# A change to a kernel

A Trainium2 kernel in raw Bass. Each change is traced through the code before it is run; then its result is given, and at the end why.

## The inputs

From the reference program:

~~~python
kernel_name = 'mk_macaron_d1_jaxref_r8_591c04'
~~~

The reference program's inputs, by name, type and shape:

~~~text
L0_attn_x: float32 [4, 512, 128]
L0_attn_Wa: float32 [128, 16]
L0_attn_ba: float32 [16]
L0_attn_We: float32 [128, 16]
L0_attn_be: float32 [16]
L0_attn_Wi: float32 [128, 128]
L0_attn_Wo: float32 [128, 128]
L0_attn_Wv: float32 [128, 128]
L0_attn_Wout: float32 [128, 128]
L0_attn_chi: float32 [16]
L0_attn_beta_p: float32 [16]
L0_attn_iv_p: float32 [16]
L0_attn_ov_p: float32 [16]
L0_ffn_gate_w: float32 [128, 8]
L0_ffn_Wg: float32 [8, 128, 256]
L0_ffn_Wu: float32 [8, 128, 256]
L0_ffn_Wd: float32 [8, 256, 128]
~~~

## The kernel

This version passes the check below. Parts that the changes do not touch are left out, as marked.

~~~python
import math
from contextlib import ExitStack
import concourse.bass as bass
from concourse import mybir
P = 128
F32 = mybir.dt.float32
F32R = mybir.dt.float32r
F16 = mybir.dt.float16
BF16 = mybir.dt.bfloat16
U32 = mybir.dt.uint32
I32 = mybir.dt.int32
ALU = mybir.AluOpType
ACT = mybir.ActivationFunctionType
AX = mybir.AxisListType
LOWEST = -3.0e38
LN_EPS = 1e-5
SUM_EPS = 1e-8
class Steps:
    def __init__(self, eng, sem, turn=0, per=0):
        self.eng, self.sem, self.before, self.n, self.per = eng, sem, turn * per, 0, per
    def did(self, ins):
        self.n += 1
        ins.then_inc(self.sem, 1)
    def settle(self):
        self.eng.wait_ge(self.sem, self.before + self.n)
    def end_turn(self):
        assert self.n == self.per, (self.n, self.per)
def macaron_block(nc, x_in, Wa, ba, We, be, Wi, Wo, Wv, Wout, chi, beta_p, iv_p, ov_p, gate_w, Wg, Wu, Wd, out):
    B, S, D = x_in.shape
    H = Wa.shape[1]
    DH = D // H
    E, _, I = Wg.shape
    K = max(1, int(S / E * 2))
    C = S // P
    CL = C // 2
    T = B * C
    BE = B * E
    MI = I // P
    G = 4
    HG = H // G
    PARTS = 4
    ROWS = PARTS * DH
    TILE = P // 2
    MAX_ROW = TILE - 1
    PAIRS = HG // 2
    VW = 32
    SCORE_SCALE = 1.0 / math.sqrt(DH)
    assert D == P and K == P and S == 512 and DH == 8 and H == 16 and MI == 2 and E == 8 and BE == 32
    with ExitStack() as ctx:
        def sb(name, shape, dt=F32):
            return ctx.enter_context(nc.sbuf_tensor(name, shape, dt))
        def sem(name):
            return ctx.enter_context(nc.semaphore(name))
# ... lines 54 to 58 left out
        earlier = sb("earlier", [P, P], F16)
# ... lines 60 to 139 left out
        parts_dram = nc.dram_tensor("parts_dram", [2, B, H, DH, PARTS, S], F32, kind="Internal").ap()
        k_rows_dram = nc.dram_tensor("k_rows_dram", [TILE - ROWS, G * PAIRS * S], F32, kind="Internal").ap()
        ps = ctx.enter_context(nc.psum_tensor("ps", [P, 8, 512], F32))
# ... lines 143 to 152 left out
        def by(n, name):
            return [sem(f"{name}{i}") for i in range(n)]
        dve_norm, var_ready, std_ready = by(3, "dve_norm"), by(3, "var_ready"), by(3, "std_ready")
        xn_ready, xn_turned, xnT_ready = by(3, "xn_ready"), by(3, "xn_turned"), by(3, "xnT_ready")
# ... lines 157 to 173 left out
        scatter_ready = by(2, "scatter_ready")
        scatter_done = by(2, "scatter_done")
        scattered, moeT_ready = by(2, "scattered"), by(2, "moeT_ready")
        moe_turned, x_added = by(2, "moe_turned"), by(2, "x_added")
        qk_projected, qk_hi_ready, qk_lo_ready = sem("qk_projected"), sem("qk_hi_ready"), sem("qk_lo_ready")
        hi_stored, lo_stored = ([by(2, f"{name}_stored{u}_") for u in range(2)] for name in ("hi", "lo"))
        vae_projected, vae_ready = sem("vae_projected"), sem("vae_ready")
        gate_exp_ready, gate_one_ready, gates_ready = sem("gate_exp_ready"), sem("gate_one_ready"), sem("gates_ready")
        swap_ready, wout_swapped, dve_rot, act_rot, rot_ready = (
            sem("swap_ready"), sem("wout_swapped"), sem("dve_rot"), sem("act_rot"), sem("rot_ready"))
        stacks_loaded, max_rows_loaded = by(G, "stacks_loaded"), by(G, "max_rows_loaded")
        max_scores_ready = sem("max_scores_ready")
        max_taken = sem("max_taken")
        max_turned, max_rows_ready = sem("max_turned"), sem("max_rows_ready")
        scores_ready = sem("scores_ready")
        probs_ready = sem("probs_ready")
        probs_used = sem("probs_used")
        values_ready = sem("values_ready")
        heads_copied = sem("heads_copied")
        heads_turned = sem("heads_turned")
        dve_heads = sem("dve_heads")
        heads_normed = sem("heads_normed")
        combined_turned, combinedT_ready = sem("combined_turned"), sem("combinedT_ready")
        attention_out, x_attended = sem("attention_out"), sem("x_attended")
        RING = 3
        head_starts = [(hidden_ready[l], MI) for l in range(2)] + [(weighted_ready[l], 1) for l in range(2)] + [
            (scatter_done[l], 2) for l in range(2)] + [
            (max_taken, RING), (scores_ready, 1), (probs_ready, RING), (probs_used, C), (heads_copied, 1),
            (heads_turned, 2), (heads_normed, 1)]
        MAX_UNITS = HG * C
        EXP_UNITS = C * HG
        STACK_DMAS = 2 * 2 * 16
        def ring_bank(step, u):
            return (MAX_UNITS * step + u) % RING
        def max_unit(u):
            return u // HG, (u + 1) % HG
        def ring_wait(n, step, u, first_step):
            return n * MAX_UNITS + (u + 1 + (RING - 1 if step == first_step and u == 0 else 0))
        TURN_BANK, OUT_BANK = (0, 0, 0, 4), (1, 1, 1, 5)
        HEADS_AT, TURN_AT = 3, 4
        NORM_AT = 9
        def after(i, o, per, more=0):
            return i * (2 * per) + (per * o + more)
        def pick_bank(n):
            return 2 + 2 * (n % 3)
        block = ctx.enter_context(nc.Block())
        @block.sync
        def _(sp):
            for b in range(B):
                sp.dma_start(x[:, b * C:(b + 1) * C, :], x_in[b].rearrange("(c p) d -> p c d", p=P)).then_inc(x_loaded[b], 16)
            sp.dma_start(gate_sb[:], gate_w).then_inc(gate_loaded, 16)
            def load_expert(l, e, u):
                sp.dma_start(w_gu[:, u:u + 1, 0, :], Wg.rearrange("e d i -> d e i")[:, bass.ds(e, 1), :]).then_inc(expert_loaded[l][u], 16)
                sp.dma_start(w_gu[:, u:u + 1, 1, :], Wu.rearrange("e d i -> d e i")[:, bass.ds(e, 1), :]).then_inc(expert_loaded[l][u], 16)
                sp.dma_start(wd_sb[:, u:u + 1], Wd.rearrange("e (m p) d -> p e m d", p=P)[:, bass.ds(e, 1)]).then_inc(expert_loaded[l][u], 16)
            load_expert(0, 0, 0)
            load_expert(0, 1, 1)
            for dst, src in ((wi_sb[:], Wi), (wo_sb[:], Wo), (wvae_sb[:, 0:D], Wv), (wvae_sb[:, D:D + H], Wa),
                             (wvae_sb[:, D + H:], We), (wout_sb[:], Wout),
                             (bias_row[:, D:D + H], ba.rearrange("(a h) -> a h", a=1).broadcast_to([P, H])),
                             (bias_row[:, D + H:], be.rearrange("(a h) -> a h", a=1).broadcast_to([P, H]))):
                sp.dma_start(dst, src).then_inc(attn_weights_loaded, 16)
            for n, param in enumerate((beta_p, iv_p, ov_p, chi)):
                each_row = param.rearrange("(h r a) -> h r a", r=1, a=1).broadcast_to([H, DH, 1])
                sp.dma_start(head_params[:, n:n + 1], each_row).then_inc(attn_weights_loaded, 16)
            sp.wait_ge(consts_made, 7)
            quarter_rows = k_rows_dram.rearrange("r (q n t) -> (r q) n t", q=4, t=S // 2)
            sp.dma_start(quarter_rows, zeros[:].bitcast(F32).unsqueeze(1).broadcast_to([P, 4, S // 2])).then_inc(k_rows_stored, 16)
            sp.wait_ge(k_rows_stored, 16)
            sp.wait_ge(ones_row_made, 1)
            sp.dma_start(k_rows_dram[TILE - ROWS - 1:TILE - ROWS].rearrange("r (a t) -> r a t", t=64),
                         ones_row[:].unsqueeze(1).broadcast_to([1, G * PAIRS * S // 64, 64])).then_inc(k_rows_stored, 16)
            def load_experts(l):
                with sp.Fori(1, E // 2) as i:
                    for u in range(2):
                        sp.wait_ge(down_done[l], 2 * i + (u - 1))
                        load_expert(l, 2 * i + u, u)
            load_experts(0)
            def store_parts(b):
                for half, (parts, ready, stored) in enumerate(((part_hi, qk_hi_ready, hi_stored), (part_lo, qk_lo_ready, lo_stored))):
                    for qk in range(2):
                        blocks = parts_dram[qk, b].rearrange("h d (m n) t -> m n (h d) t", m=2)
                        sp.wait_ge(ready, 2 * b + qk + 1)
                        twice = blocks[half] if qk == 0 else blocks[:, half]
                        sp.dma_start(twice.rearrange("n r t -> r n t"),
                                     parts[:, b % 2, qk, :].bitcast(F32).unsqueeze(1).broadcast_to([P, 2, S])).then_inc(stored[b % 2][qk], 16)
            def load_stacks(b, g):
                for qk, stack in enumerate((q_stack, k_stack)):
                    rows = parts_dram[qk].rearrange("b (g pp jj) d a t -> g jj b (d a) pp t", g=G, pp=PAIRS)
                    for jj in range(2):
                        sp.dma_start(stack[TILE * jj:TILE * jj + ROWS, g].bitcast(F32),
                                     rows[g, jj, bass.ds(b, 1)].squeeze(0)).then_inc(stacks_loaded[g], 16)
            def load_max_rows(n, g):
                sp.wait_ge(max_rows_ready, n + 1)
                for jj in range(2):
                    row = q_stack[TILE * jj + MAX_ROW:TILE * jj + TILE, g]
                    sp.dma_start(row.bitcast(F32).rearrange("r pp (c t) -> r (pp c) t", c=C),
                                 max_rows[2 * C * jj:2 * C * (jj + 1), g % 2, :].bitcast(F32)).then_inc(max_rows_loaded[g], 16)
# ... lines 272 to 309 left out
        def _(pool):
# ... lines 311 to 332 left out
            def attention_constants():
                nc.gpsimd.memset(bias_row[:, 0:D], 0.0).then_inc(pool_consts, 1)
                nc.gpsimd.memset(v_ext[:], 0.0).then_inc(pool_consts, 1)
                pool.wait_ge(pool_consts, 4)
                nc.gpsimd.memset(v_ext[:, :, :, :, DH + 1:DH + 2], 1.0).then_inc(attention_consts, 1)
            def halves(l):
                for b in range(B):
                    t = slice(b * C, (b + 1) * C)
                    pool.wait_ge(xn_ready[2 * l], C * (b + 1))
                    nc.gpsimd.tensor_copy(xn_hi[:, t], xn[:, t]).then_inc(pool_halves[l], 1)
                    pool.wait_ge(pool_halves[l], b + 1)
                    nc.gpsimd.tensor_tensor(xn_lo[:, t], xn[:, t], xn_hi[:, t], ALU.subtract).then_inc(halves_ready[l], 1)
            def affinity_parts(l):
# ... lines 346 to 349 left out
                sources = (aff, rest[:, 0], rest[:, 1])
                done = 0
                for n in range(3):
                    for cl in range(CL):
                        last = nc.gpsimd.tensor_copy(parts[:, cl, :, :, 2 + n], sources[n][:, cl])
                        last.then_inc(pool_facts[l] if n < 2 else facts_ready[l], 1)
                    if n < 2:
                        done += CL
                        pool.wait_ge(pool_facts[l], done)
                        for cl in range(CL):
                            nc.gpsimd.tensor_tensor(rest[:, n, cl], sources[n][:, cl], parts[:, cl, :, :, 2 + n], ALU.subtract).then_inc(pool_facts[l], 1)
                        done += CL
                        pool.wait_ge(pool_facts[l], done)
            def split_weights(l):
                def split(i, o):
                    u = o % 2
                    pool.wait_ge(w_hi_ready[l], after(i, o, 1, 1))
                    nc.gpsimd.tensor_tensor(w_lo[:, u].rearrange("p k i -> p (k i)"), w_gu[:, u].rearrange("p k i -> p (k i)"),
                                            w_hi[:, u].rearrange("p k i -> p (k i)").bitcast(F32), ALU.subtract).then_inc(w_lo_ready[l], 1)
                split(0, 0)
                split(0, 1)
                with pool.Fori(0, E // 2 - 1) as i:
                    for o in (2, 3):
                        split(i, o)
# ... lines 374 to 379 left out
            def extend_values(b):
                for g in range(G):
                    if not isinstance(b, int):
                        pool.wait_ge(probs_used, b * (C * G) + (C * (g - G) + 2 * C))
                    heads = slice(g * HG, (g + 1) * HG)
                    ex = expression[:, bass.ds(b * C, C), heads].unsqueeze(3)
                    v = vae[:, bass.ds(b * C, C), g * HG * DH:(g + 1) * HG * DH].rearrange("p c (j d) -> p c j d", d=DH)
                    nc.gpsimd.tensor_tensor(v_ext[:, g, :, :, 0:DH], v, ex.broadcast_to([P, C, HG, DH]), ALU.mult).then_inc(values_ready, 1)
                    nc.gpsimd.tensor_copy(v_ext[:, g, :, :, DH:DH + 1], ex).then_inc(values_ready, 1)
# ... lines 389 to 395 left out
        def _(act):
            def root(n, b):
                t = slice(b * C, (b + 1) * C)
                act.wait_ge(var_ready[n], C * (b + 1))
                nc.scalar.activation(std[:, t], mean_var[:, t, 1], ACT.Sqrt, bias=norm_eps[:]).then_inc(std_ready[n], 1)
            def copy_xnT(n, b):
                act.wait_ge(xn_turned[n], b + 1)
                nc.scalar.copy(xnT[:, b, :], ps[:, b, :]).then_inc(xnT_ready[n], 1)
            def rotation():
                act.wait_ge(attn_weights_loaded, 16 * 12)
                nc.scalar.activation(hp[:, 0:3], head_params[:, 0:3], ACT.Exp, scale=-1.0).then_inc(act_rot, 1)
                nc.scalar.activation(hp[:, 3:4], head_params[:, 3:4], ACT.Tanh).then_inc(act_rot, 1)
                act.wait_ge(rot_ready, 1)
                nc.scalar.activation(hp[:, 10:12], hp[:, 8:10], ACT.Sin).then_inc(act_rot, 1)
            def round_weights(l, i, o):
                u = o % 2
                act.wait_ge(expert_loaded[l][u], 48 * i + 48 * (o // 2) + 48)
                if o > 1:
                    act.wait_ge(gate_up_done[l], after(i, o, 2 * MI, -2 * MI))
                nc.scalar.copy(w_hi[:, u].rearrange("p k i -> p (k i)"), w_gu[:, u].rearrange("p k i -> p (k i)")).then_inc(w_hi_ready[l], 1)
            def route(l):
# ... lines 417 to 422 left out
                for n in range(2 * B):
                    b, first = n // 2, 4 * (n % 2)
                    act.wait_ge(gathered[l], n + 1)
                    for k, picked in enumerate((picked_hi, picked_lo)):
                        nc.scalar.copy(picked[:, first:first + 4, b, :],
                                       ps[:, pick_bank(n) + k, :].rearrange("p (e s) -> p e s", e=4)).then_inc(picked_ready[l], 1)
            def experts(l):
                def silus(i, o):
                    for m in range(MI):
                        act.wait_ge(gate_up_done[l], after(i, o, 2 * MI, 2 * m + 1))
                        act.wait_ge(hidden_ready[l], after(i, o, MI, m + 1))
                        nc.scalar.activation(silu[:, m, :], ps[:, 4 + 2 * m, :], ACT.Silu).then_inc(silu_ready[l], 1)
                def copy_down(i, o):
                    act.wait_ge(down_done[l], after(i, o, 1, 1))
                    nc.scalar.copy(down_out[:], ps[:, 6, :]).then_inc(down_copied[l], 1)
# ... lines 438 to 457 left out
            def copy_qk_hi(b):
                for qk in range(2):
                    act.wait_ge(qk_projected, 2 * b + qk + 1)
                    if b >= 2:
                        act.wait_ge(hi_stored[b % 2][qk], 16 * (b // 2))
                    nc.scalar.copy(part_hi[:, b % 2, qk, :], ps[:, 4 + qk, :]).then_inc(qk_hi_ready, 1)
            def copy_max_rows(n, slot):
                act.wait_ge(max_turned, n + 1)
                nc.scalar.copy(max_rows[:, slot, :], ps[0:HG * C, 7, 0:P]).then_inc(max_rows_ready, 1)
            root(1, 0)
            copy_xnT(1, 0)
            root(1, 1)
            copy_qk_hi(0)
            root(1, 2)
            copy_xnT(1, 1)
            copy_xnT(1, 2)
            root(1, 3)
            copy_qk_hi(1)
            copy_xnT(1, 3)
            copy_qk_hi(2)
            copy_qk_hi(3)
            copy_max_rows(0, 0)
            act.wait_ge(vae_ready, T // 2)
            nc.scalar.activation(gate_exp, vae[:, :, D:], ACT.Exp, scale=-1.0).then_inc(gate_exp_ready, 1)
            def copy_heads(n, slot):
                act.wait_ge(probs_used, n * C + 2 * C)
                act.wait_ge(heads_turned, n + 1)
                nc.scalar.copy(heads_out[:, slot, :], ps[:, 6, :]).then_inc(heads_copied, 1)
            def attend(b, step, has_before, has_next):
                n, g = b * G + step, step % G
                for u in range(EXP_UNITS):
                    act.wait_ge(scores_ready, n * EXP_UNITS + (u + 2))
                    if u % HG == 0:
                        act.wait_ge(probs_used, n * C + (u // HG + 1))
                    nc.scalar.activation(probs[:, u // HG, u % HG, :], ps[:, RING + ring_bank(step, u), :],
                                         ACT.Exp, scale=SCORE_SCALE).then_inc(probs_ready, 1)
                    if u == 2 and has_next:
                        copy_max_rows(n + 1, (g + 1) % 2)
                    if u == HEADS_AT and has_before:
                        copy_heads(n - 1, (g - 1) % 2)
            attend(0, 0, False, True)
            with act.Fori(0, B - 1) as b:
                for step in range(1, G + 1):
                    attend(b, step, True, True)
            for step in range(1, G):
                attend(B - 1, step, True, step < G - 1)
            for b in range(B - 1):
                root(2, b)
            copy_heads(B * G - 1, 1)
            copy_xnT(2, 0)
            copy_xnT(2, 1)
            root(2, B - 1)
            copy_xnT(2, 2)
            copy_xnT(2, 3)
            route(1)
            experts(1)
        @block.vector
        def _(dve):
            def norm_stats(n, b, steps):
                tiles = range(b * C, (b + 1) * C)
                for t in tiles:
                    steps.did(nc.vector.bn_stats(out=stats[:, t, :], in_=x[:, t, :]))
                steps.settle()
                for t in tiles:
                    nc.vector.bn_aggr(out=mean_var[:, t, :], in_=stats[:, t, :]).then_inc(var_ready[n], 1)
            def norm_apply(n, b, steps):
                t0 = slice(b * C, (b + 1) * C)
                dve.wait_ge(std_ready[n], b + 1)
                steps.did(nc.vector.reciprocal(rstd[:, t0], std[:, t0]))
                steps.settle()
                for t in range(b * C, (b + 1) * C):
                    nc.vector.tensor_scalar(xn[:, t, :], x[:, t, :], mean_var[:, t, 0:1], rstd[:, t:t + 1],
                                            ALU.subtract, ALU.mult).then_inc(xn_ready[n], 1)
            def rotation_angles(steps):
# ... lines 532 to 535 left out
                for s in range(2):
                    nc.vector.tensor_copy(swapped[:, :, s], straight[:, :, 1 - s]).then_inc(swap_ready, 1)
                steps.did(nc.vector.tensor_scalar(row_i[:, 1:2], row_i[:, 0:1], 4, None, ALU.bitwise_and))
                dve.wait_ge(act_rot, 2)
                steps.did(nc.vector.tensor_scalar(hp[:, 0:3], hp[:, 0:3], 1.0, None, ALU.add))
                steps.settle()
                steps.did(nc.vector.tensor_scalar(hp[:, 15:16], row_i[:, 1:2], -0.5, 1.0, ALU.mult, ALU.add))
# ... lines 543 to 548 left out
                steps.settle()
                nc.vector.tensor_scalar(hp[:, 9:10], hp[:, 7:8], math.pi / 2, None, ALU.add).then_inc(rot_ready, 1)
            def rotation_rows(steps):
                steps.did(nc.vector.tensor_tensor(hp[:, 12:13], hp[:, 5:6], hp[:, 6:7], ALU.mult))
# ... lines 553 to 559 left out
                steps.did(nc.vector.tensor_tensor(hp[:, 14:15], hp[:, 14:15], hp[:, 15:16], ALU.mult))
                steps.did(nc.vector.tensor_scalar(w_rot[:], wout_sb[:], hp[:, 13:14], None, ALU.mult))
                steps.settle()
                dve.wait_ge(wout_swapped, 1)
# ... lines 564 to 632 left out
            def experts(l):
                def make_place(i, o):
                    u = o % 2
                    dve.wait_ge(scatter_done[l], after(i, o, 1, 1))
                    for b in range(B):
                        nc.vector.tensor_scalar(place[:, u, b, :], token_row[:], indexT[:, b, bass.ds(2 * i + o, 1)], None,
                                                ALU.is_equal).then_inc(place_ready[l], 1)
                def gate_times_up(i, o):
                    u = o % 2
                    for m in range(MI):
                        dve.wait_ge(silu_ready[l], after(i, o, MI, m + 1))
                        dve.wait_ge(gate_up_done[l], after(i, o, 2 * MI, 2 * m + 2))
                        nc.vector.tensor_tensor(hidden[:, u, m, :], silu[:, m, :], ps[:, 5 - m, :], ALU.mult).then_inc(hidden_ready[l], 1)
                def weigh(i, o, before=True):
                    u = o % 2
                    dve.wait_ge(down_turned[l], after(i, o, 1, 1))
                    if before:
                        dve.wait_ge(scatter_ready[l], after(i, o, 2))
                    nc.vector.tensor_tensor(weighted[:], ps[:, 7, :].rearrange("p (b d) -> p b d", b=B),
                                            gateT[:, :, bass.ds(2 * i + o, 1)].broadcast_to([P, B, D]), ALU.mult).then_inc(weighted_ready[l], 1)
                    dve.wait_ge(weighted_ready[l], after(i, o, 1, 2))
                    dve.wait_ge(scatter_done[l], after(i, o, 1, 1))
                    nc.vector.tensor_copy(wy_hi[:, u], weighted[:]).then_inc(scatter_ready[l], 1)
                    dve.wait_ge(scatter_ready[l], after(i, o, 2, 1))
                    nc.vector.tensor_tensor(wy_lo[:, u], weighted[:], wy_hi[:, u].bitcast(F32), ALU.subtract).then_inc(scatter_ready[l], 1)
# ... lines 658 to 660 left out
                gate_times_up(0, 1)
                weigh(0, 0, before=False)
                make_place(0, 1)
                with dve.Fori(0, E // 2 - 1) as i:
# ... lines 665 to 669 left out
            def add_moe(l, b):
                dve.wait_ge(moe_turned[l], b + 1)
                xs = x[:, b * C:(b + 1) * C, :].rearrange("p c d -> p (c d)")
                nc.vector.tensor_tensor(xs, xs, ps[:, 4 + b, :], ALU.add).then_inc(x_added[l], 1)
            def take_max(n, step, u):
                g = step % G
                qt, j = max_unit(u)
                dve.wait_ge(max_scores_ready, n * MAX_UNITS + (u + 1))
                col = 2 * (j % 2) + j // 2
                nc.vector.tensor_reduce(neg_max[:, g, col, qt:qt + 1], ps[:, ring_bank(step, u), :], AX.X, ALU.max, negate=True).then_inc(max_taken, 1)
            def take_maxima(n, units):
                for u in units:
                    take_max(n, n, u)
            steps = Steps(dve, dve_norm[0])
            for b in range(B):
# ... lines 685 to 689 left out
            route(0)
            experts(0)
            def split_qk_lo(b):
                for qk in range(2):
                    dve.wait_ge(qk_hi_ready, 2 * b + qk + 1)
                    if b >= 2:
                        dve.wait_ge(lo_stored[b % 2][qk], 16 * (b // 2))
                    nc.vector.tensor_tensor(part_lo[:, b % 2, qk, :], ps[:, 4 + qk, :], part_hi[:, b % 2, qk, :].bitcast(F32),
                                            ALU.subtract).then_inc(qk_lo_ready, 1)
            def add_bias(b):
                for w in range(2):
                    n = 2 * b + w
                    dve.wait_ge(vae_projected, n + 1)
                    nc.vector.tensor_tensor(vae[:, 2 * n:2 * n + 2, :], ps[:, 6 + w, 0:2 * (D + 2 * H)].rearrange("p (t f) -> p t f", t=2),
                                            bias_row[:].unsqueeze(1).broadcast_to([P, 2, D + 2 * H]), ALU.add).then_inc(vae_ready, 1)
            steps = Steps(dve, dve_norm[1])
            add_moe(0, 0)
            for b in range(B):
                dve.wait_ge(x_added[0], b + 1)
                norm_stats(1, b, steps)
                if b < B - 1:
                    add_moe(0, b + 1)
                    norm_apply(1, b, steps)
                if b == B - 2:
                    split_qk_lo(0)
            norm_apply(1, B - 1, steps)
            dve.wait_ge(attention_consts, 1)
            add_bias(0)
            split_qk_lo(1)
            add_bias(1)
            split_qk_lo(2)
            add_bias(2)
            take_maxima(0, range(MAX_UNITS))
            split_qk_lo(3)
            take_maxima(1, range(MAX_UNITS // 2))
            add_bias(3)
            take_maxima(1, range(MAX_UNITS // 2, MAX_UNITS))
            dve.wait_ge(gate_exp_ready, 1)
            nc.vector.tensor_scalar(gate_one, gate_exp, 1.0, None, ALU.add).then_inc(gate_one_ready, 1)
            dve.wait_ge(gate_one_ready, 1)
            nc.vector.reciprocal(expression[:], gate_one[:, :, H:]).then_inc(gates_ready, 1)
            nc.vector.tensor_scalar(z_weight[:], gate_one[:, :, 0:H], SUM_EPS, None, ALU.mult).then_inc(gates_ready, 1)
            dve.wait_ge(gates_ready, 2)
            def norm_heads(b, g, steps, between=lambda: None):
                n = b * G + g
                dve.wait_ge(heads_turned, n + 3)
                o = ps[:, 7, :].rearrange("p (c j w) -> p c j w", c=C, j=HG)
                zw = z_weight[:, bass.ds(b * C, C), g * HG:(g + 1) * HG]
                steps.did(nc.vector.tensor_tensor(den_a[:], o[:, :, :, DH + 1], zw, ALU.mult))
                between()
                steps.settle()
                steps.did(nc.vector.tensor_tensor(den_b[:], o[:, :, :, DH], den_a[:], ALU.add))
                between()
                steps.settle()
                steps.did(nc.vector.reciprocal(den_r[:], den_b[:]))
                between()
                steps.settle()
                dst = combined[:, bass.ds(b * C, C), g * HG * DH:(g + 1) * HG * DH].rearrange("p c (j d) -> p c j d", j=HG)
                nc.vector.tensor_tensor(dst, o[:, :, :, 0:DH], den_r[:].unsqueeze(3).broadcast_to([P, C, HG, DH]),
                                        ALU.mult).then_inc(heads_normed, 1)
            def attend(b, step, steps, has_max):
                n = b * G + step
                units = iter(range(MAX_UNITS) if has_max else ())
                def take(count):
                    for _ in range(count):
                        u = next(units, None)
                        if u is not None:
                            take_max(n + 2, step + 2, u)
                take(NORM_AT)
                if step > 0:
                    norm_heads(b, step - 1, steps, lambda: take(1))
                take(MAX_UNITS)
            attend(0, 0, None, True)
            with dve.Fori(0, B - 1) as b:
                steps = Steps(dve, dve_heads, b, 3 * G)
                for step in range(1, G + 1):
                    attend(b, step, steps, True)
                steps.end_turn()
            def copy_combined(b):
                dve.wait_ge(combined_turned, b + 1)
                nc.vector.tensor_copy(combinedT[:, b, :], ps[:, TURN_BANK[b], :]).then_inc(combinedT_ready, 1)
            def add_attention(b):
                dve.wait_ge(attention_out, b + 1)
                xs = x[:, b * C:(b + 1) * C, :].rearrange("p c d -> p (c d)")
                nc.vector.tensor_tensor(xs, xs, ps[:, OUT_BANK[b], :], ALU.add).then_inc(x_attended, 1)
                dve.wait_ge(x_attended, b + 1)
                norm_stats(2, b, norm_steps)
            steps = Steps(dve, dve_heads, B - 1, 3 * G)
            norm_steps = Steps(dve, dve_norm[2])
            attend(B - 1, 1, steps, True)
            copy_combined(0)
            add_attention(0)
            copy_combined(1)
            norm_heads(B - 1, 1, steps)
            add_attention(1)
            copy_combined(2)
            add_attention(2)
            norm_heads(B - 1, 2, steps)
            norm_apply(2, 0, norm_steps)
            norm_heads(B - 1, 3, steps)
            copy_combined(3)
            norm_apply(2, 1, norm_steps)
            add_attention(3)
            norm_apply(2, 2, norm_steps)
            norm_apply(2, 3, norm_steps)
            route(1)
            experts(1)
            for b in range(B):
                add_moe(1, b)
        @block.tensor
        def _(pe):
            def chunk(c):
                return slice(c * P, (c + 1) * P)
            def turn_xn(n, b):
                for c in range(C):
                    pe.wait_ge(xn_ready[n], C * b + c + 1)
                    last = nc.tensor.transpose(ps[:, b, chunk(c)], xn[:, C * b + c, :], ident[:])
                last.then_inc(xn_turned[n], 1)
            def logits(l, b):
                pe.wait_ge(xnT_ready[2 * l], b + 1)
                for c in range(C):
                    col = ((c % CL * 2 + c // CL) * B + b) * E
                    last = nc.tensor.matmul(ps[:, 4, col:col + E], xnT[:, b, chunk(c)], gate_sb[:], start=True, stop=True)
                last.then_inc(logits_ready[l], 1)
            def route(l):
                pe.wait_ge(affinity_ready[l], 1)
                for cl in range(CL):
                    last = nc.tensor.transpose(ps[0:2 * BE, 5, chunk(cl)], affinity[:, cl].rearrange("p h b e -> p (h b e)"), ident[:])
                last.then_inc(affinity_turned[l], 1)
                if l == 0:
                    pe.wait_ge(swap_ready, 2)
                    pe.wait_ge(attn_weights_loaded, 16 * 12)
                    nc.tensor.matmul(ps[:, 7, 0:D], swap_rows[:], wout_sb[:], start=True, stop=True).then_inc(wout_swapped, 1)
                pe.wait_ge(threshold_ready[l], 1)
# ... lines 824 to 827 left out
                nc.tensor.matmul(before[:, :, 0:1], earlier[:], marks[:, :, 0:1], start=True, stop=True, skip_group_check=True)
                nc.tensor.matmul(before[:, :, 1:C + 1], ones[:], marks[:], start=True, stop=False, skip_group_check=True)
                nc.tensor.matmul(before[:, :, 1:C], earlier[:], marks[:, :, 1:C], start=False, stop=False, skip_group_check=True)
                for lag in range(2, C + 1):
                    last = nc.tensor.matmul(before[:, :, lag:C + 1], ones[:], marks[:, :, 0:C + 1 - lag], start=False, stop=lag == C, skip_group_check=True)
                last.then_inc(marks_counted[l], 1)
                if l == 0:
# ... lines 835 to 854 left out
            def experts(l):
                pe.wait_ge(picked_ready[l], 4 * B)
                def gate_up(i, o):
# ... lines 858 to 860 left out
                    def product(bank, k, cols):
                        nc.tensor.matmul(ps[:, bank, :], w_hi[:, u, k, cols], tokens_hi, start=True, stop=False)
                        nc.tensor.matmul(ps[:, bank, :], w_hi[:, u, k, cols], tokens_lo, start=False, stop=False)
                        nc.tensor.matmul(ps[:, bank, :], w_lo[:, u, k, cols], tokens_hi, start=False, stop=True).then_inc(gate_up_done[l], 1)
                    for m in range(MI):
                        cols = slice(m * P, (m + 1) * P)
                        if m == 1 and o > 0:
                            pe.wait_ge(down_copied[l], after(i, o, 1))
                        product(4 + 2 * m, 0, cols)
# ... lines 870 to 872 left out
                def down(i, o):
                    u = o % 2
                    pe.wait_ge(hidden_ready[l], after(i, o, MI, 2 * MI))
                    for m in range(MI):
                        last = nc.tensor.matmul(ps[:, 6, :], wd_sb[:, u, m, :], hidden[:, u, m, :], start=(m == 0), stop=(m == MI - 1))
                    last.then_inc(down_done[l], 1)
                def turn_down(i, o):
                    pe.wait_ge(down_copied[l], after(i, o, 1, 1))
                    pe.wait_ge(weighted_ready[l], after(i, o, 1, 1))
                    for b in range(B):
                        last = nc.tensor.transpose(ps[:, 7, chunk(b)], down_out[:, chunk(b)], ident[:])
                    last.then_inc(down_turned[l], 1)
                def scatter(i, o, final):
                    u = o % 2
                    pe.wait_ge(place_ready[l], after(i, o, B, B))
                    pe.wait_ge(scatter_ready[l], after(i, o, 2, 2))
                    for b in range(B):
                        nc.tensor.matmul(ps[:, b, :], wy_hi[:, u, b, :], place[:, u, b, :], start=False, stop=False, skip_group_check=True)
                        last = nc.tensor.matmul(ps[:, b, :], wy_lo[:, u, b, :], place[:, u, b, :], start=False, stop=final, skip_group_check=True)
                        if final:
                            last.then_inc(scattered[l], 1)
                    if not final:
                        last.then_inc(scatter_done[l], 1)
                gate_up(0, 0)
# ... lines 897 to 902 left out
                with pe.Fori(0, E // 2 - 1) as i:
                    for o in (1, 2):
                        down(i, o)
                        gate_up(i, o + 1)
                        turn_down(i, o)
                        scatter(i, o - 1, False)
                down(0, E - 1)
                turn_down(0, E - 1)
                scatter(0, E - 2, False)
                scatter(0, E - 1, True)
                pe.wait_ge(weighted_ready[l], E + 1)
# ... lines 914 to 926 left out
            experts(0)
            def project_qk(b):
                pe.wait_ge(xnT_ready[1], b + 1)
                if b == 0:
                    pe.wait_ge(x_added[0], 2)
                for qk, w in enumerate((wi_sb, wo_sb)):
                    if b > 0:
                        pe.wait_ge(qk_lo_ready, 2 * (b - 1) + qk + 1)
                    nc.tensor.matmul(ps[:, 4 + qk, :], w[:], xnT[:, b, :], start=True, stop=True).then_inc(qk_projected, 1)
            def project_vae(b):
                pe.wait_ge(xnT_ready[1], b + 1)
                if b == 0:
                    pe.wait_ge(x_added[0], B)
                for w in range(2):
                    if b > 0:
                        pe.wait_ge(vae_ready, 2 * (b - 1) + w + 1)
                    if b == 3 and w == 1:
                        pe.wait_ge(max_rows_ready, 1)
                    for c in range(2):
                        f = slice(c * (D + 2 * H), (c + 1) * (D + 2 * H))
                        last = nc.tensor.matmul(ps[:, 6 + w, f], xnT[:, b, chunk(2 * w + c)], wvae_sb[:], start=True, stop=True)
                    last.then_inc(vae_projected, 1)
            turn_xn(1, 0)
            project_qk(0)
            turn_xn(1, 1)
            turn_xn(1, 2)
            project_vae(0)
            project_qk(1)
            project_vae(1)
            turn_xn(1, 3)
            project_qk(2)
            project_vae(2)
            def max_scores(n, step, u):
                g = step % G
                qt, j = max_unit(u)
                rows, pp = slice(TILE * (j % 2), TILE * (j % 2) + MAX_ROW), j // 2
                pe.wait_ge(max_taken, ring_wait(n, step, u, 3))
                nc.tensor.matmul(ps[:, ring_bank(step, u), :], q_stack[rows, g, pp, chunk(qt)], k_stack[rows, g, pp, :],
                                 start=True, stop=True).then_inc(max_scores_ready, 1)
            def turn_max(n, g, normed):
                pe.wait_ge(max_taken, n * MAX_UNITS + (MAX_UNITS + RING))
                if normed is not None:
                    pe.wait_ge(heads_normed, normed)
                of_heads = neg_max[:, g].rearrange("p h c -> p (h c)")
                nc.tensor.transpose(ps[0:HG * C, 7, 0:P], of_heads, ident[:]).then_inc(max_turned, 1)
            def scores(n, step, u):
                g, c, j = step % G, u // HG, u % HG
                pe.wait_ge(probs_ready, ring_wait(n, step, u, 1))
                rows, pp = slice(TILE * (j % 2), TILE * (j % 2) + TILE), j // 2
                nc.tensor.matmul(ps[:, RING + ring_bank(step, u), :], k_stack[rows, g, pp, chunk(c)], q_stack[rows, g, pp, :],
                                 start=True, stop=True).then_inc(scores_ready, 1)
            def products(n, g, c):
                pe.wait_ge(probs_ready, n * EXP_UNITS + (HG * c + HG + RING))
                if c == 0:
                    pe.wait_ge(values_ready, 2 * n + 2)
                    pe.wait_ge(heads_copied, n + 1)
                for j in range(HG):
                    last = nc.tensor.matmul(ps[32 * j:32 * j + 32, 6, :], v_ext[:, g, c, j, :], probs[:, c, j, :],
                                            start=(c == 0), stop=(c == C - 1))
                last.then_inc(probs_used, 1)
            def turn_heads(n, g, rows):
                pe.wait_ge(heads_copied, n + 2)
                pe.wait_ge(max_rows_ready, rows)
                pe.wait_ge(heads_normed, n + 1)
                for qt in range(C):
                    last = nc.tensor.transpose(ps[:, 7, chunk(qt)], heads_out[:, g % 2, chunk(qt)], ident[:])
                last.then_inc(heads_turned, 1)
            def attend(b, step, first=False, last_batch=False):
                g, n = step % G, b * G + step
                pe.wait_ge(max_rows_loaded[g], (b + step // G) * 32 + 32)
                has_max = not last_batch or step < 2
                if has_max:
                    pe.wait_ge(stacks_loaded[(g + 2) % G], (b + (step + 2) // G) * STACK_DMAS + STACK_DMAS)
                has_next = not last_batch or step < G - 1
                for k in range(MAX_UNITS // 2):
                    scores(n, step, 2 * k)
                    if has_max:
                        max_scores(n + 2, step + 2, 2 * k)
                    scores(n, step, 2 * k + 1)
                    if has_max:
                        max_scores(n + 2, step + 2, 2 * k + 1)
                    if k == 0 and has_next:
                        turn_max(n + 1, (g + 1) % G, None if first else n)
                    if last_batch and step > 1:
                        done = 2 * (step - 2) + k // 4
                        if k % 4 == 0 and done < B - 1:
                            turn_combined(done)
                        if k % 4 == 2 and done < B - 1:
                            project_out(done)
                    if k == 1 and not first:
                        products(n - 1, (g - 1) % G, C - 1)
                    if k in (3, 5, 7):
                        products(n, g, k // 2 - 1)
                    if not first and k == TURN_AT:
                        turn_heads(n - 1, g - 1, n + (2 if has_next else 1))
            def first_maxima(n, units):
                pe.wait_ge(stacks_loaded[n], STACK_DMAS)
                for u in units:
                    max_scores(n, n, u)
            pe.wait_ge(xnT_ready[1], B)
            pe.wait_ge(k_rows_filled, 32)
            first_maxima(0, range(RING))
            project_qk(3)
            first_maxima(0, range(RING, MAX_UNITS))
            pe.wait_ge(vae_ready, 2 * 3)
            turn_max(0, 0, None)
            first_maxima(1, range(MAX_UNITS // 2))
            project_vae(3)
            first_maxima(1, range(MAX_UNITS // 2, MAX_UNITS))
            pe.wait_ge(vae_ready, 2 * B)
            pe.wait_ge(qk_lo_ready, 2 * B)
            attend(0, 0, first=True)
            with pe.Fori(0, B - 1) as b:
                for step in range(1, G + 1):
                    attend(b, step)
            def turn_combined(b):
                pe.wait_ge(heads_normed, G * (b + 1) + 1)
                if 0 < b < B - 1:
                    pe.wait_ge(combinedT_ready, b)
                for c in range(C):
                    last = nc.tensor.transpose(ps[:, TURN_BANK[b], chunk(c)], combined[:, C * b + c, :], ident[:])
                last.then_inc(combined_turned, 1)
            def project_out(b):
                pe.wait_ge(combinedT_ready, b + 1)
                if 0 < b < B - 1:
                    pe.wait_ge(x_attended, b)
                for c in range(C):
                    last = nc.tensor.matmul(ps[:, OUT_BANK[b], chunk(c)], combinedT[:, b, chunk(c)], w_rot[:], start=True, stop=True)
                last.then_inc(attention_out, 1)
            for step in range(1, G):
                attend(B - 1, step, last_batch=True)
            products(B * G - 1, G - 1, C - 1)
            turn_heads(B * G - 1, G - 1, B * G)
            turn_xn(2, 0)
            turn_combined(3)
            project_out(3)
            turn_xn(2, 1)
            pe.wait_ge(x_attended, B)
            logits(1, 0)
            turn_xn(2, 2)
            logits(1, 1)
            turn_xn(2, 3)
            logits(1, 2)
            logits(1, 3)
            route(1)
            experts(1)
_INS = ["L0_attn_x", "L0_attn_Wa", "L0_attn_ba", "L0_attn_We", "L0_attn_be", "L0_attn_Wi", "L0_attn_Wo", "L0_attn_Wv",
        "L0_attn_Wout", "L0_attn_chi", "L0_attn_beta_p", "L0_attn_iv_p", "L0_attn_ov_p", "L0_ffn_gate_w", "L0_ffn_Wg",
        "L0_ffn_Wu", "L0_ffn_Wd"]
_OUTS = [((4, 512, 128), "float32")]
def kernel(**inputs):
# ... lines 1078 to 1080 left out
    from concourse.bass_utils import run_bass_kernel_spmd as _run
    nc = _bacc.Bacc("TRN2", target_bir_lowering=False, num_devices=1)
    arrays, args = {}, []
    for name in _INS:
        a = _np.ascontiguousarray(inputs[name])
        arrays[f"in_{name}_dram"] = a
        args.append(nc.dram_tensor(f"in_{name}_dram", a.shape, _mybir.dt.from_np(a.dtype), kind="ExternalInput").ap())
    for i, (shape, dtype) in enumerate(_OUTS):
        dt = _mybir.dt.from_np(_np.dtype(dtype))
        args.append(nc.dram_tensor(f"out_{i}_dram", shape, dt, kind="ExternalOutput").ap())
    macaron_block(nc, *args)
    r = _run(nc, [arrays], core_ids=[0])
    got = tuple(r.results[0][f"out_{i}_dram"] for i in range(len(_OUTS)))
    return got[0]
~~~

## The check

Each version is built for the chip and then run in the instruction-level simulator with its race detector on. The run must end, and the outputs must be finite and agree with the reference within bounds. A version can fail by a data race, a semaphore race, a deadlock, NaN or inf, wrong values, a read of memory that it has not written, or a refusal by the build. The simulator fills memory that was never written with NaN and refuses most reads of bytes that still belong to an earlier tile.

## Change 1, to the kernel above

~~~diff
--- before.py
+++ after.py
@@ -207,11 +207,17 @@
             return (MAX_UNITS * step + u) % RING
         def max_unit(u):
             return u // HG, (u + 1) % HG
-        def ring_wait(n, step, u, first_step):
-            return n * MAX_UNITS + (u + 1 + (RING - 1 if step == first_step and u == 0 else 0))
+        def ring_wait(n, step, u, first_step, first=0):
+            return n * MAX_UNITS + (u + 1 + (RING - 1 if step == first_step and u == first else 0))
         TURN_BANK, OUT_BANK = (0, 0, 0, 4), (1, 1, 1, 5)
-        HEADS_AT, TURN_AT = 3, 4
-        NORM_AT = 9
+        HEADS_AT, TURN_AT, TURN_MAX_AT = 3, 2, 4
+        NORM_AT = 6
+        LATE = MAX_UNITS // 2
+        TURN_COMBINED_AT = {(2, 5): 0, (3, 0): 1, (3, 4): 2}
+        PROJECT_AT = {(2, 7): 0, (3, 2): 1, (3, 6): 2}
+        def units_beside(n, step, late=True, early=True):
+            return ([(n + 1, step + 1, u) for u in range(LATE, MAX_UNITS)] if late else []) + (
+                [(n + 2, step + 2, u) for u in range(LATE)] if early else [])
         def after(i, o, per, more=0):
             return i * (2 * per) + (per * o + more)
         def pick_bank(n):
@@ -491,7 +497,7 @@
                         act.wait_ge(probs_used, n * C + (u // HG + 1))
                     nc.scalar.activation(probs[:, u // HG, u % HG, :], ps[:, RING + ring_bank(step, u), :],
                                          ACT.Exp, scale=SCORE_SCALE).then_inc(probs_ready, 1)
-                    if u == 2 and has_next:
+                    if u == 2 * TURN_MAX_AT + 2 and has_next:
                         copy_max_rows(n + 1, (g + 1) % 2)
                     if u == HEADS_AT and has_before:
                         copy_heads(n - 1, (g - 1) % 2)
@@ -723,7 +729,6 @@
             split_qk_lo(3)
             take_maxima(1, range(MAX_UNITS // 2))
             add_bias(3)
-            take_maxima(1, range(MAX_UNITS // 2, MAX_UNITS))
             dve.wait_ge(gate_exp_ready, 1)
             nc.vector.tensor_scalar(gate_one, gate_exp, 1.0, None, ALU.add).then_inc(gate_one_ready, 1)
             dve.wait_ge(gate_one_ready, 1)
@@ -747,23 +752,23 @@
                 dst = combined[:, bass.ds(b * C, C), g * HG * DH:(g + 1) * HG * DH].rearrange("p c (j d) -> p c j d", j=HG)
                 nc.vector.tensor_tensor(dst, o[:, :, :, 0:DH], den_r[:].unsqueeze(3).broadcast_to([P, C, HG, DH]),
                                         ALU.mult).then_inc(heads_normed, 1)
-            def attend(b, step, steps, has_max):
+            def attend(b, step, steps, early=True):
                 n = b * G + step
-                units = iter(range(MAX_UNITS) if has_max else ())
+                units = iter(units_beside(n, step, early=early))
                 def take(count):
                     for _ in range(count):
-                        u = next(units, None)
-                        if u is not None:
-                            take_max(n + 2, step + 2, u)
+                        unit = next(units, None)
+                        if unit is not None:
+                            take_max(*unit)
                 take(NORM_AT)
                 if step > 0:
                     norm_heads(b, step - 1, steps, lambda: take(1))
                 take(MAX_UNITS)
-            attend(0, 0, None, True)
+            attend(0, 0, None)
             with dve.Fori(0, B - 1) as b:
                 steps = Steps(dve, dve_heads, b, 3 * G)
                 for step in range(1, G + 1):
-                    attend(b, step, steps, True)
+                    attend(b, step, steps)
                 steps.end_turn()
             def copy_combined(b):
                 dve.wait_ge(combined_turned, b + 1)
@@ -776,15 +781,15 @@
                 norm_stats(2, b, norm_steps)
             steps = Steps(dve, dve_heads, B - 1, 3 * G)
             norm_steps = Steps(dve, dve_norm[2])
-            attend(B - 1, 1, steps, True)
+            attend(B - 1, 1, steps)
+            attend(B - 1, 2, steps, early=False)
             copy_combined(0)
             add_attention(0)
             copy_combined(1)
-            norm_heads(B - 1, 1, steps)
             add_attention(1)
+            norm_heads(B - 1, 2, steps)
             copy_combined(2)
             add_attention(2)
-            norm_heads(B - 1, 2, steps)
             norm_apply(2, 0, norm_steps)
             norm_heads(B - 1, 3, steps)
             copy_combined(3)
@@ -960,7 +965,7 @@
                 g = step % G
                 qt, j = max_unit(u)
                 rows, pp = slice(TILE * (j % 2), TILE * (j % 2) + MAX_ROW), j // 2
-                pe.wait_ge(max_taken, ring_wait(n, step, u, 3))
+                pe.wait_ge(max_taken, ring_wait(n, step, u, 2, LATE))
                 nc.tensor.matmul(ps[:, ring_bank(step, u), :], q_stack[rows, g, pp, chunk(qt)], k_stack[rows, g, pp, :],
                                  start=True, stop=True).then_inc(max_scores_ready, 1)
             def turn_max(n, g, normed):
@@ -994,31 +999,32 @@
             def attend(b, step, first=False, last_batch=False):
                 g, n = step % G, b * G + step
                 pe.wait_ge(max_rows_loaded[g], (b + step // G) * 32 + 32)
-                has_max = not last_batch or step < 2
-                if has_max:
-                    pe.wait_ge(stacks_loaded[(g + 2) % G], (b + (step + 2) // G) * STACK_DMAS + STACK_DMAS)
-                has_next = not last_batch or step < G - 1
+                late, early = not last_batch or step < G - 1, not last_batch or step < 2
+                has_next = late
+                units = iter(units_beside(n, step, late, early))
+                def max_product():
+                    unit = next(units, None)
+                    if unit is not None:
+                        max_scores(*unit)
                 for k in range(MAX_UNITS // 2):
+                    if k == LATE // 2 and early:
+                        pe.wait_ge(stacks_loaded[(g + 2) % G], (b + (step + 2) // G) * STACK_DMAS + STACK_DMAS)
                     scores(n, step, 2 * k)
-                    if has_max:
-                        max_scores(n + 2, step + 2, 2 * k)
+                    max_product()
                     scores(n, step, 2 * k + 1)
-                    if has_max:
-                        max_scores(n + 2, step + 2, 2 * k + 1)
-                    if k == 0 and has_next:
+                    max_product()
+                    if not first and k == TURN_AT:
+                        turn_heads(n - 1, g - 1, n + 1)
+                    if k == TURN_MAX_AT and has_next:
                         turn_max(n + 1, (g + 1) % G, None if first else n)
-                    if last_batch and step > 1:
-                        done = 2 * (step - 2) + k // 4
-                        if k % 4 == 0 and done < B - 1:
-                            turn_combined(done)
-                        if k % 4 == 2 and done < B - 1:
-                            project_out(done)
+                    if last_batch and (step, k) in TURN_COMBINED_AT:
+                        turn_combined(TURN_COMBINED_AT[step, k])
+                    if last_batch and (step, k) in PROJECT_AT:
+                        project_out(PROJECT_AT[step, k])
                     if k == 1 and not first:
                         products(n - 1, (g - 1) % G, C - 1)
                     if k in (3, 5, 7):
                         products(n, g, k // 2 - 1)
-                    if not first and k == TURN_AT:
-                        turn_heads(n - 1, g - 1, n + (2 if has_next else 1))
             def first_maxima(n, units):
                 pe.wait_ge(stacks_loaded[n], STACK_DMAS)
                 for u in units:
@@ -1032,7 +1038,6 @@
             turn_max(0, 0, None)
             first_maxima(1, range(MAX_UNITS // 2))
             project_vae(3)
-            first_maxima(1, range(MAX_UNITS // 2, MAX_UNITS))
             pe.wait_ge(vae_ready, 2 * B)
             pe.wait_ge(qk_lo_ready, 2 * B)
             attend(0, 0, first=True)
~~~

### Trace

1. Hunks in order.
 - Helpers: `ring_wait` gains `first`; `TURN_AT` 4→2, new `TURN_MAX_AT` = 4, `NORM_AT` 9→6, `LATE` = 8; two tables for the tail; `units_beside`.
 - ACT `attend`: `copy_max_rows` (bank 7 → `max_rows`) moves from u=2 to u=10.
 - DVE: the second half of `take_maxima(1, ...)` goes; `attend` takes late units of n+1, then early units of n+2 (banks 0-2, `neg_max`, `max_taken`).
 - DVE tail: `attend(B - 1, 2, steps, early=False)` is added and the norms are reordered.
 - PE `max_scores`: the extra ring wait moves to step 2, u=8.
 - PE `attend`: `turn_heads` at k=2, `turn_max` at k=4 (both bank 7), the `stacks_loaded` wait at k=4, table-driven `turn_combined`/`project_out` (banks 0 and 1).
 - PE start: the second half of `first_maxima(1, ...)` goes.

2. Unit order. HG=4 and C=4, so MAX_UNITS=16. Before the attends, PE issues and DVE takes units 0..15 of n=0 and 0..7 of n=1. `attend(0,0)` gives n=1 units 8..15 and n=2 units 0..7; step 1 continues with n=2 unit 8. A middle trip, b=1 and step 4 (n=8), gives n=9 units 8..15 and n=10 units 0..7. In the last batch, step 1 (n=13) gives 14 late and 15 early; step 2 gives 15 late only; step 3 gives none. PE and DVE agree, 256 units in all, so each `max_scores_ready` wait meets its own unit.

3. Does the ring break at the back edge? The last unit of a trip is step 6, u=7: 103 % 3 = 1. The next is step 2, u=8: 40 % 3 = 1, the same bank. `max_taken` starts at 3, so the normal wait N+1 means N-2 units taken; with RING-1 added it means all N taken. The condition `step == first_step and u == first` with (2, LATE) catches exactly this unit. The next unit, 41, uses bank 2, last used by 101, three places back: N-2 covers it. `attend(B-1, 1)` also enters at (2, 8). The scores ring keeps first_step 1 and u=0. Closed.

4. Stacks. Late units of n+1 use the stack that the preceding attend waited for at its k=4; for n=1, `first_maxima(1, ...)` waited. Early units begin as the ninth product, at k=4, after `if k == LATE // 2 and early` waits. Closed on the PE side; some SP lines are left out, but they are not altered.

5. Can the new placement deadlock? DVE takes six units, then waits in `norm_heads` for turned heads. PE issues those six at k=0..2 and then `turn_heads(n - 1, ...)`. That waits for `heads_copied` ≥ n+1, which ACT gives at u=3, with scores 0..5 already issued, and for `max_rows_ready` ≥ n+1, given in attend n-1 at u=10. `turn_max` at k=4 needs the eight late units of n+1, all issued by k=3. ACT's u=10 copy needs that turn; scores 8 and 9 precede it on PE, and score 10 follows at k=5. No cycle appears.

6. In the attends bank 7 has two PE writers: `turn_heads` writes `ps[:, 7, chunk(qt)]`, all 512 columns; `turn_max` writes `ps[0:HG * C, 7, 0:P]`, partitions 0..15, columns 0..127. The readers there are `norm_heads` on DVE (`o = ps[:, 7, :]`) and `copy_max_rows` on ACT. The old order in attend n was `turn_max(n+1)` at k=0, then `turn_heads(n-1)` at k=4. It is now `turn_heads(n-1)` at k=2, then `turn_max(n+1)` at k=4. Does `turn_max` now wait until heads n-1 have been read?

7. Its waits: `pe.wait_ge(max_taken, n * MAX_UNITS + (MAX_UNITS + RING))` and `pe.wait_ge(heads_normed, normed)`, with `None if first else n` unchanged. `heads_normed` starts at 1, so after the norm of index m it is m+2. The value n therefore means that heads n-2 are normed. The norm of n-1 would bring n+1. In attend n=1 the wait is for 1, met by the head start before any norm has run.

8. Does `max_taken` order them instead? DVE attend n=1: `take(NORM_AT)` takes n=2 units 8..13; `norm_heads(0, 0)` issues `den_a`, `between` takes unit 14; `den_b`, then unit 15; `reciprocal`, then n=3 unit 0; and only then `nc.vector.tensor_tensor(dst, o[:, :, :, 0:DH], ...)` reads bank 7. Unit 15 of n=2 completes the value 2*16+16+3 = 51 that `turn_max(2, ...)` needs. PE is thus released with the reciprocal, a reduction and the last product still ahead on DVE.

9. Could some other PE wait between k=2 and k=4 cover it? `products(n, g, 0)` at k=3 waits for `probs_ready`, `values_ready` and `heads_copied`, from ACT and GpSimd. The printed `extend_values` waits for `probs_used`, not for `heads_normed`. `scores` waits for `probs_ready`. The `stacks_loaded` wait is for an SP load; some SP lines are unseen, but the first such loads are for early n and cannot serve as an explicit read-release of bank 7 in what is printed. The early `max_scores` waits count only earlier takes, the second at k=4 needing units through 14. None waits for the final multiply.

10. So on PE `turn_max(2)` may write partitions 0..15, columns 0..127 of bank 7 while, or before, DVE reads `o[:, :, :, 0:DH]` there for heads 0. The Trainium skill's PSUM page says that a TensorE write and a VectorE read in one bank and quadrant at one time collide, with an error and wrong data. ACT's `copy_max_rows` read of bank 7 is likewise unordered with that DVE read. The pattern repeats at n=2 and later.

11. Remaining places. Tail: `turn_combined(0)` at (2,5) writes bank 0 after `turn_max(15)` has waited for all 256 takes, so the ring is drained. DVE's `norm_heads(B - 1, 2, steps)` needs `turn_heads(14)` at (3,2), issued ahead of `project_out(1)` there; DVE's `add_attention(1)` follows from that. `project_out(2)` at (3,6) needs `copy_combined(2)`, which follows. No cycle. `attend(0,0)` passes None, but bank 7 is covered there by `pe.wait_ge(vae_ready, 2 * B)`.

12. Forecast: the unchanged `normed` value n is one short for the swapped bank-7 order. The unordered write against DVE's read arises first in attend n=1, on the ordinary schedule. Wrong values would follow from it, but the race detector should report the bank-7 pair first.

Verdict before the run: it fails with a data race (chance of passing: 4 in 100).

### Result

The version failed with a data race.

~~~text
PsumBankConflict: PSUM bank conflict (core 0): DVE READ(ps) and the earlier PE WRITE(ps) both use PSUM bank 7, partitions 0-31, and nothing orders them: the earlier instruction is PE instruction #605 and engine DVE is only synchronized with PE instructions through #602.
Prior Instruction I-3761 :  PE Matmult wait:S[heads_normed]>=R[PE_tmp_3637] out=[dt.float32@ps_set+3584:[[4096, 16], [1, 128]]] in=[dt.float32@ident_set:[[128, 128], [1, 128]], dt.float32@neg_max_set+32:[[64, 128], [1, 16]]] start_tensor_calc=True stop_tensor_calc=True is_transpose=True tile_size=(128, 32) tile_position=(0, 0)  update:S[max_turned]++1
Current Instruction I-2096 : DVE TensorTensor out=[dt.float32@combined_set:R[DVE_tmp_2101][[2048, 128], [128, 4], [1, 32]]] in=[dt.float32@ps_set+3584:[[4096, 128], [32, 16], [1, 8]], dt.float32@den_r_set:[[16, 128], [1, 16], [0, 8]]] op=AluOpType.mult  update:S[heads_normed]++1
~~~

## Trying a fix

Steps 7 to 10 found this. PE #605 (I-3761) is their `turn_max(2)`: `ps_set+3584` starts bank 7, `neg_max_set+32` is group 2. DVE's I-2096 is the final multiply, synchronized only through #602. The swapped order requires `heads_normed` ≥ n+1; changing the shared call covers every later step too.

~~~diff
--- before.py
+++ after.py
@@ -1017,5 +1017,5 @@
                         turn_heads(n - 1, g - 1, n + 1)
                     if k == TURN_MAX_AT and has_next:
-                        turn_max(n + 1, (g + 1) % G, None if first else n)
+                        turn_max(n + 1, (g + 1) % G, None if first else n + 1)
                     if last_batch and (step, k) in TURN_COMBINED_AT:
                         turn_combined(TURN_COMBINED_AT[step, k])
~~~

The norm of n-1 brings `heads_normed` to n+1, so its last bank-7 read precedes `turn_max(n+1)`. The new risk is a deadlock: that norm takes three units in between, at most the ninth product, which PE issues at k=4 before the turn. In step 2 of the last batch only two remain, issued by k=3. `turn_heads` at k=2 also precedes. The remaining risk is a fault hidden in the moved stack accesses, whose SP lines are partly left out. Chance of passing: 85 in 100.

The patched version passed the check.

The run confirms that waiting for `n + 1` orders the DVE read before the turn, and that no deadlock or second fault appears in the simulator; the patched version was not run on a chip. The patch cures the fault. It gives up the overlap of `turn_max(n + 1, ...)` with the norm of heads n-1, and keeps the rest of the change. The printed code shows no other place to mend.

## Why change 1 failed

One PSUM bank and quadrant may be used by one engine at a time; the Trainium skill's PSUM page gives the rule. Before the change, `turn_heads(n - 1, ...)` at k=4 followed `turn_max(n + 1, ...)` at k=0, so bank 7 still held heads n-2 at that turn and a wait for n was enough. A chip would be harmed: the transpose can overwrite the head sums before they are read, or collide with the read.

The trace in hindsight. Steps 7 and 8 decided it, and both hold: the `heads_normed` count one short, and the `max_taken` increment that releases PE ahead of the final multiply. Step 3 has one miscount: in the order 101, 102, 103, 40, 41, unit 101 is four places before unit 41, not three; the wait covers it all the same. Step 9 leaned partly on SP lines left out; the message confirms that nothing ordered the pair. Step 10's further claim, ACT's `copy_max_rows` read against the DVE read, is not named by the message; it too is closed in the patched version, since that copy follows `turn_max`. The run that passed also settles the doubts over ring, stacks and deadlock, for the simulator.

To carry over. When two writers of one PSUM bank swap their order within a loop step, recount each writer's semaphore threshold with the head start included, and check that the writer's waits, taken together, cannot be met before the last read of what the other writer left has completed.
